# A change to a kernel

A Trainium2 kernel in raw Bass. Each change is traced through the code before it is run; then its result is given, and at the end why.

## The inputs

The reference program's inputs, by name, type and shape:

~~~text
x: float32 [32, 112, 256]
ctx_768: float32 [32, 375, 192]
L0_xattn_Wq: float32 [256, 1024]
L0_xattn_Wkv: float32 [192, 2048]
L0_xattn_Wproj: float32 [1024, 256]
L0_xattn_bproj: float32 [256]
L0_ffn_gate_w: float32 [256, 8]
L0_ffn_gate_up_w: float32 [8, 256, 1024]
L0_ffn_down_w: float32 [8, 512, 256]
~~~

## The kernel

This version passes the check below. Parts that the changes do not touch are left out, as marked.

~~~python
from contextlib import ExitStack
import numpy as np
import concourse.bass as bass
from concourse import mybir
from concourse.alu_op_type import AluOpType as ALU
F32 = mybir.dt.float32
F32R = mybir.dt.float32r
BF16 = mybir.dt.bfloat16
I32 = mybir.dt.int32
U32 = mybir.dt.uint32
ACT = mybir.ActivationFunctionType
AX = mybir.AxisListType
B, LQ, C = 32, 112, 256
LKV, CTX = 375, 192
H, DK = 16, 64
HD = H * DK
P = 128
NP = B // 2
KT, KR = 3, LKV // 3
# ... lines 20 to 25 stand in the diff
G = 4
E, FF = 8, 512
TOK = B * LQ
CAP = TOK // P * P
assert CAP == TOK
STRIDE = CAP + P
NT = (2 * TOK + E * (P - 1)) // P
assert NT % 4 == 3
# ... lines 34 to 58 stand in the diff
    return sum(it[2] != "V" for it in items)
class Ahead:
    def __init__(self, i):
        self.items = START if i is None else LAST if isinstance(i, int) and i == NP - 1 else PAIR
# ... lines 63 to 65 left out
        self.n0 = base * len(START) + k * len(PAIR)
        self.split0 = base * n_split(START) + k * n_split(PAIR)
        self.v0 = base * (len(START) - n_split(START)) + k * (len(PAIR) - n_split(PAIR))
        self.bank0 = base * len(START) % 2
    def at(self, odd, step):
        return [k for k, it in enumerate(self.items) if it[0] == odd and it[1] == step]
    def find(self, odd, kind, a):
        return [k for k, it in enumerate(self.items) if (it[0], it[2], it[3]) == (odd, kind, a)][0]
    def bank(self, k):
        return (self.bank0 + k) % 2
    def made(self, k):
        return self.n0 + k + 1
    def split(self, k):
        return self.split0 + n_split(self.items[:k + 1])
    def values(self, k):
        return self.v0 + k + 1 - n_split(self.items[:k + 1])
    def split_in_pair_before(self, odd, kind, a):
        k = [n for n, it in enumerate(PAIR) if (it[0], it[2], it[3]) == (odd, kind, a)][0]
        return self.split0 - n_split(PAIR[k + 1:])
# ... lines 85 to 87 left out
def known(v):
    return isinstance(v, int)
def there(v, end):
    return not known(v) or 0 <= v < end
# ... lines 92 to 107 left out
def attention_and_experts(nc, x, ctx_in, Wq, Wkv, Wproj, bproj, gate_w, gate_up_w, down_w, out):
# ... lines 109 to 111 left out
    with ExitStack() as stack:
# ... lines 113 to 116 left out
        def sb(name, shape, dt):
            bytes_ = int(np.prod(shape[1:])) * (2 if dt == BF16 else 4)
            t = nc.alloc_sbuf_tensor_at(name, shape, dt, offset=place["at"])
            place["at"] += (bytes_ + 31) // 32 * 32
            assert place["at"] <= base + size, name
            return t
        def sem(name):
            return stack.enter_context(nc.semaphore(name))
        ident = sb("ident", [P, P], F32)
        before = sb("before", [LQ, LQ], BF16)
# ... lines 127 to 143 left out
        WqL = sb("WqL", [P, 2, HD], F32R)
        WkvH = sb("WkvH", [P, 2 * HD], F32R)
        WkvL = sb("WkvL", [P, 2 * HD], F32R)
        WkvT = sb("WkvT", [P, 2 * HD], F32R)
        WkvU = sb("WkvU", [P, 2 * HD], F32R)
        y_sb = sb("y_sb", [KR, 2, KT, 2 * P], F32)
        yA_h = sb("yA_h", [P, 2, LKE], F32R)
        yA_l = sb("yA_l", [P, 2, LKE], F32R)
        yB = sb("yB", [P, 2, LKE], F32R)
        K_h = sb("K_h", [P, NJ, LKE], F32R)
        K_l = sb("K_l", [P, NJ, LKE], F32R)
# ... lines 155 to 161 stand in the diff
        WpH = sb("WpH", [P, NJ, C], F32R)
        WpL = sb("WpL", [P, NJ, C], F32R)
        gw = sb("gw", [P, 2, E], F32)
        bias = sb("bias", [LQ, C], F32)
# ... lines 166 to 172 stand in the diff
        xT_h = sb("xT_h", [P, 2, 2 * LQ], F32R)
        xT_l = sb("xT_l", [P, 2, 2 * LQ], F32R)
# ... lines 175 to 187 left out
        neg_top = sb("neg_top", [LQ, 1], F32)
# ... lines 189 to 232 left out
        banks = [stack.enter_context(nc.psum_tensor(f"bank{k}", [P, 512], F32)) for k in range(8)]
        S_ps, PT_ps, A_ps, O_ps, C_ps = banks[0:2], banks[2:4], banks[4:6], banks[6], banks[7]
# ... lines 235 to 239 left out
        passed = sem("passed")
# ... lines 241 to 245 left out
        made = sem("made")
        hi_done, lo_done = sem("hi_done"), sem("lo_done")
# ... lines 248 to 257 stand in the diff
        st2, ag2, eps2, rs2, hn_done = sem("st2"), sem("ag2"), sem("eps2"), sem("rs2"), sem("hn_done")
        hnT_made, hnT_done = sem("hnT_made"), sem("hnT_done")
        logits_made, top_neg, gates_done = sem("logits_made"), sem("top_neg"), sem("gates_done")
# ... lines 261 to 288 left out
        def load_expert(eng, e):
            eng.dma_start(Wgu[:, e, 1].bitcast(F32), gate_up_w[e].rearrange("(k p) n -> p k n", p=P)).then_inc(wgu_raw[e], 16)
# ... lines 291 to 403 left out
        def _(pool):
# ... lines 405 to 433 left out
            def norm_x(pair):
                pool.wait_ge(ag1, 2 * pair + 2)
                pool.sem_inc(passed, 1)
                pool.tensor_scalar(std1[:, :, 0], mv1[:, :, 1], EPS, None, ALU.add).then_inc(eps1, 1)
                pool.wait_ge(eps1, pair + 1)
# ... lines 439 to 445 stand in the diff
                    pool.tensor_scalar(xn[:, r, :], x_sb[:, r, :], mv1[:, r, 0:1], std1[:, r, 1:2],
                                       ALU.subtract, ALU.mult).then_inc(xn_done, 1)
            norm_x(0)
# ... lines 449 to 452 left out
            pool.tensor_tensor(wp_lo, raw[:, 1, :], wp_hi.bitcast(F32), ALU.subtract).then_inc(wp_done, 1)
            def scatter(b, slot):
# ... lines 455 to 457 left out
                pool.sem_inc(passed, 1)
# ... lines 459 to 461 left out
            def lo_of_expert(e):
                pool.tensor_tensor(Wgu[:, e, 1], Wgu[:, e, 1].bitcast(F32), Wgu[:, e, 0].bitcast(F32),
                                   ALU.subtract).then_inc(wgu_lo[0], 1)
            def split_expert(e):
                pool.wait_ge(wgu_raw[e], 16)
# ... lines 467 to 475 stand in the diff
                            pool.wait_ge(small_in, 32)
                        if not known(b) or b >= 2:
                            pool.wait_ge(x2_done, b - 1)
                        pool.tensor_tensor(x_bias[:, odd, :], x_res[:, odd, :], bias[:], ALU.add).then_inc(xb_done, 1)
                    if there(b - 2, B):
                        scatter(b - 2, odd)
                    if there(b - 1, B):
                        pool.wait_ge(ag2, b)
                        pool.sem_inc(passed, 1)
# ... lines 485 to 490 left out
                        pool.sem_inc(passed, 1)
                        for k, signal in enumerate((hn_done, hn_twin)):
                            pool.tensor_scalar(hn[:, 1 - odd, k, 0:C], x2[:, 1 - odd, :], mv2[:, 0:1], std2[:, 1:2],
                                               ALU.subtract, ALU.mult).then_inc(signal, 1)
                    if known(i) and i == NP and not odd:
                        pool.wait_ge(wgu_hi, 4)
# ... lines 497 to 502 stand in the diff
                        pool.iota(pad_rows[:, :, C:C + 1], [[P, E], [1, 1]], base=2 * TOK, channel_multiplier=1,
                                  allow_small_or_imprecise_dtypes=True).then_inc(pads_ready, 1)
                    if known(i) and i == NP - 1 and odd:
# ... lines 506 to 512 left out
            def four_tiles(i):
                for k in range(4):
                    t = 4 * i + k
                    if there(t - 1, NT):
                        pool.wait_ge(y_done, t)
                        pool.wait_ge(dest_done, t)
                        pool.sem_inc(passed, 1)
# ... lines 520 to 524 left out
        def _(act):
# ... lines 526 to 528 left out
            def evacuate(a, k):
# ... lines 530 to 532 left out
                if kind == "V":
                    half, t = arg
# ... lines 535 to 539 left out
                elif kind == "yT":
                    slot = 0 if step < 0 else odd
                    dst = (yA_h if arg == 0 else yB)[:, slot, 0:LKV]
                    nc.scalar.copy(dst, src[:, 0:LKV]).then_inc(hi_done, 1)
# ... lines 544 to 546 left out
            def hi_of_experts(first, end):
                for e in range(first, end):
                    act.wait_ge(wgu_raw[e], 16)
                    nc.scalar.copy(Wgu[:, e, 0], Wgu[:, e, 1].bitcast(F32)).then_inc(wgu_hi, 1)
# ... lines 551 to 555 left out
            evacuate(a, 2)
            evacuate(a, 3)
# ... lines 558 to 605 stand in the diff
            act.wait_ge(x2_out[0], 16 * NP)
            act.wait_ge(x2_out[1], 16 * NP + 16)
            act.wait_ge(scattered[0], 32 * NP)
            act.wait_ge(scattered[1], 32 * NP)
            def hi_of_rows(t, slot):
                act.wait_ge(hT_made, t + 1)
                nc.scalar.copy(hT_h[:, slot].rearrange("p k n -> p (k n)"), hT_ps[:, 0:2 * P]).then_inc(hT_hi, 1)
# ... lines 613 to 637 left out
        def _(dve):
            def norm_x(pair):
                dve.wait_ge(x_in, 16 * (pair + 1))
                if not known(pair) or pair > 0:
                    dve.wait_ge(xn_done, 2 * pair)
                for r in range(2):
                    nc.vector.bn_stats(stat1[:, r, :], x_sb[:, r, :]).then_inc(st1, 1)
                for r in range(2):
                    dve.wait_ge(st1, 2 * pair + 1 + r)
                    dve.sem_inc(passed, 1)
                    nc.vector.bn_aggr(mv1[:, r, :], stat1[:, r, :]).then_inc(ag1, 1)
            def low_part(a, k):
                odd, step, kind, arg = a.items[k]
                if kind == "V":
                    return
                src = A_ps[a.bank(k)]
                dve.wait_ge(hi_done, a.split(k))
                if kind == "K":
                    lo, ps, hi = K_l[:, arg, :], src[:, 0:LKE], K_h[:, arg, :]
                elif kind == "q":
                    lo, ps, hi = q_l[:, arg, :], src[:, 0:2 * LQ], q_h[:, arg, :]
                elif kind == "yT":
                    slot = 0 if step < 0 else odd
                    if arg == 0:
                        lo, ps, hi = yA_l[:, slot, 0:LKV], src[:, 0:LKV], yA_h[:, slot, 0:LKV]
                    else:
                        lo, ps, hi = yB[CT:P, slot, 0:LKV], src[CT:P, 0:LKV], yB[CT:P, slot, 0:LKV]
                else:
                    lo, hi = xT_l[:, :, arg * LQ:arg * LQ + LQ], xT_h[:, :, arg * LQ:arg * LQ + LQ]
                    ps = src[:, 0:2 * LQ].rearrange("p (k q) -> p k q", k=2)
                nc.vector.tensor_tensor(lo, ps, hi.bitcast(F32), ALU.subtract).then_inc(lo_done, 1)
# ... lines 669 to 671 left out
            norm_x(0)
            dve.wait_ge(w_hi, 1)
            nc.vector.tensor_tensor(WkvL[:], raw[:, 0, :], WkvH[:].bitcast(F32), ALU.subtract).then_inc(w_lo, 1)
            dve.wait_ge(w_hi, 2)
            nc.vector.tensor_tensor(WkvU[:], raw[:, 1, :], WkvT[:].bitcast(F32), ALU.subtract).then_inc(w_lo, 1)
            low_part(a, 2)
            low_part(a, 3)
            dve.wait_ge(w_hi, 3)
            nc.vector.scalar_tensor_tensor(WqL[:].rearrange("p k n -> p (k n)"), raw[:, 0, :], SCALE,
                                           WqH[:].rearrange("p k n -> p (k n)").bitcast(F32),
# ... lines 682 to 697 stand in the diff
                if not known(b) or b >= 2:
                    dve.wait_ge(x2_out[slot], 16 * i)
                nc.vector.tensor_tensor(x2[:, slot, :], C_ps[0:LQ, 0:C], x_bias[:, slot, :], ALU.add).then_inc(x2_done, 1)
                dve.wait_ge(x2_done, b + 1)
                nc.vector.bn_stats(stat2[:], x2[:, slot, :]).then_inc(st2, 1)
                dve.wait_ge(st2, b + 1)
                if not known(b) or b >= 1:
                    dve.wait_ge(hn_twin, b)
                dve.sem_inc(passed, 1)
                nc.vector.bn_aggr(mv2[:], stat2[:]).then_inc(ag2, 1)
            def lo_of_experts(first, end):
                for e in range(first, end):
                    dve.wait_ge(wgu_hi, e - 1)
                    nc.vector.tensor_tensor(Wgu[:, e, 1], Wgu[:, e, 1].bitcast(F32), Wgu[:, e, 0].bitcast(F32),
                                            ALU.subtract).then_inc(wgu_lo[1], 1)
            def choose(b):
                dve.wait_ge(gates_done, b + 1)
                dve.sem_inc(passed, 1)
                nc.vector.max(top[:], gates[:]).then_inc(top_done, 1)
                dve.wait_ge(top_done, b + 1)
                dve.sem_inc(passed, 1)
                nc.vector.max_index(top_i[:], top[:], gates[:]).then_inc(topi_done, 1)
            def mark(b, slot):
                dve.wait_ge(topi_done, b + 1)
                nc.vector.tensor_copy(top_f[:], top_i[:, 0:2]).then_inc(topf_done, 1)
                nc.vector.tensor_reduce(top_sum[:], top[:, 0:2], AX.X, ALU.add).then_inc(tsum_done, 1)
                dve.wait_ge(topf_done, b + 1)
                nc.vector.tensor_tensor(onehot[:], iota_e[0:LQ, :].unsqueeze(1).to_broadcast([LQ, 2, E]),
                                        top_f[:].unsqueeze(2).to_broadcast([LQ, 2, E]),
                                        ALU.is_equal).then_inc(onehot_done, 1)
                dve.wait_ge(tsum_done, b + 1)
                nc.vector.reciprocal(inv_top[:], top_sum[:]).then_inc(tinv_done, 1)
                dve.wait_ge(onehot_done, b + 1)
                nc.vector.tensor_tensor(chosen[:], onehot[:, 0, :], onehot[:, 1, :], ALU.add).then_inc(chosen_done, 1)
                dve.wait_ge(tinv_done, b + 1)
                nc.vector.tensor_scalar(hn[:, slot, :, C + 1], top[:, 0:2], inv_top[:, 0:1], None, ALU.mult).then_inc(kept, 1)
                if not known(b) or b >= 1:
                    dve.wait_ge(next_dest, b)
                nc.vector.tensor_copy(hn[:, slot, :, C], dest[:]).then_inc(kept, 1)
                nc.vector.tensor_scalar(dest[:], dest[:], float(LQ), None, ALU.add).then_inc(next_dest, 1)
            def assign(b, slot):
                dve.wait_ge(counts_made, b + 1)
                nc.vector.tensor_tensor(bin_at[:], C_ps[0:LQ, 0:E], running[0:LQ, :], ALU.add).then_inc(binat_done, 1)
                dve.wait_ge(binat_done, b + 1)
                nc.vector.tensor_tensor(running[:], C_ps[:, E:2 * E], running[:], ALU.add).then_inc(running_done, 1)
                nc.vector.tensor_tensor(picked[:], onehot[:], bin_at[:].unsqueeze(1).to_broadcast([LQ, 2, E]),
                                        ALU.mult).then_inc(picked_done, 1)
                dve.wait_ge(picked_done, b + 1)
                nc.vector.tensor_reduce(rank2[:], picked[:], AX.X, ALU.add).then_inc(rank_done, 1)
# ... lines 747 to 808 stand in the diff
            def step(ins):
                done[0] += 1
# ... lines 811 to 813 left out
            step(nc.vector.tensor_tensor(pad_row[:], iota_p[:], running[:], ALU.add))
            step(nc.vector.tensor_tensor(t_cmp[:], running[:].unsqueeze(2).to_broadcast([P, E, CAP // P]),
                                         iota_tile[:].unsqueeze(1).to_broadcast([P, E, CAP // P]), ALU.is_gt))
            step(nc.vector.tensor_reduce(n_tiles[:], t_cmp[:], AX.X, ALU.add))
            step(nc.vector.tensor_tensor(t_ee[:], n_tiles[:].unsqueeze(1).to_broadcast([P, E, E]), le_mask[:], ALU.mult))
# ... lines 819 to 866 left out
        def _(pe):
            mm = nc.tensor.matmul
            def split_product(dst, pairs):
                todo = [(w, m) for wh, wl, mh, ml in pairs for w, m in ((wh, mh), (wh, ml), (wl, mh))]
                for n, (w, m) in enumerate(todo):
                    last = mm(dst, w, m, start=n == 0, stop=n == len(todo) - 1)
                return last
            def make(a, k, pair):
                odd, step, kind, arg = a.items[k]
                dst = A_ps[a.bank(k)]
                if not a.first or k >= 2:
                    if k >= 2:
                        if a.items[k - 2][2] == "V":
                            pe.wait_ge(v_done, a.values(k - 2))
                        else:
                            pe.wait_ge(lo_done, a.split(k - 2))
                    else:
                        pe.wait_ge(lo_done, a.split0 - 1 + k)
                slot = 1 - odd
                if kind == "yT":
                    slot = 0 if step < 0 else odd
                    pe.wait_ge(y_in[slot], 32 * (1 if a.first else pair + 2))
                    for t in range(KT):
                        last = nc.tensor.transpose(dst[:, t * KR:t * KR + KR], y_sb[:, slot, t, arg * P:arg * P + P],
                                                   ident[0:KR, 0:KR])
                elif kind == "xT":
                    pe.wait_ge(xn_done, 2 * (0 if a.first else pair + 1) + arg + 1)
                    for t in range(2):
                        last = nc.tensor.transpose(dst[:, t * LQ:t * LQ + LQ], xn[:, arg, t * P:t * P + P],
                                                   ident[0:LQ, 0:LQ])
                elif kind == "K":
                    if arg == 0:
                        pe.wait_ge(lo_done, context_split(a, odd))
                    c = slice(arg * P, arg * P + P)
# ... lines 901 to 907 stand in the diff
                    last = split_product(dst[:, 0:2 * LQ], [(WqH[:, t, c], WqL[:, t, c], xT_h[:, t, :], xT_l[:, t, :])
                                                            for t in range(2)])
                else:
                    half, t = arg
                    if half:
                        slot = odd
                    c = slice(HD + half * 512, HD + half * 512 + 512)
                    last = product_ctx(dst[0:KR, :], c, slot, slice(t * KR, t * KR + KR), False)
                last.then_inc(made, 1)
            def product_ctx(dst, c, slot, rows, weights_stay):
                todo = [(WkvH[:, c], yA_h[:, slot, rows]), (WkvH[:, c], yA_l[:, slot, rows]),
                        (WkvL[:, c], yA_h[:, slot, rows]), (WkvT[:, c], yB[:, slot, rows]),
                        (WkvU[:, c], yB[:, slot, rows])]
                for n, (w, y) in enumerate(todo):
                    last = mm(dst, w if weights_stay else y, y if weights_stay else w,
                              start=n == 0, stop=n == len(todo) - 1)
                return last
            def context_split(a, odd):
                if a.first:
                    return 2
                if odd:
                    return a.split(a.find(0, "yT", 1))
                return a.split_in_pair_before(1, "yT", 1)
            pe.wait_ge(consts, N_CONSTS)
            a = Ahead(None)
            for k in range(len(a.items)):
# ... lines 934 to 1015 stand in the diff
                        last = mm(C_ps[0:LQ, 0:E], hnT[:, t, :], gw[:, t, :], start=t == 0, stop=t == 1)
                    last.then_inc(logits_made, 1)
            def pair(i):
# ... lines 1019 to 1037 stand in the diff
            pe.wait_ge(running_done, B)
            def turn_rows(i, t, slot):
                pe.wait_ge(h_in_ld[slot], 16 * (i + 1))
                for j in range(2):
                    last = nc.tensor.transpose(hT_ps[:, j * P:j * P + P], h_in[:, slot, j * P:j * P + P], ident[:])
                last.then_inc(hT_made, 1)
# ... lines 1044 to 1096 left out
def kernel(**inputs):
# ... lines 1098 to 1101 left out
    for name in _INS:
        a = np.ascontiguousarray(inputs[name])
        arrays[f"in_{name}"] = a
        args.append(nc.dram_tensor(f"in_{name}", a.shape, mybir.dt.from_np(a.dtype), kind="ExternalInput").ap())
# ... lines 1106 to 1109 left out
~~~

## The check

Each version is built for the chip and then run in the instruction-level simulator with its race detector on. The run must end, and the outputs must be finite and agree with the reference within bounds. A version can fail by a data race, a semaphore race, a deadlock, NaN or inf, wrong values, a read of memory that it has not written, or a refusal by the build. The simulator fills memory that was never written with NaN and refuses most reads of bytes that still belong to an earlier tile.

## Change 1, to the kernel above

~~~diff
--- before.py
+++ after.py
@@ -20,6 +20,8 @@
 LKE = LKV + 1
 NJ = HD // P
 HB = H // 2
+HP = H // 2
+HALF = HP // 2
 CT = CTX - P
 EPS = 1e-5
 SCALE = DK ** -0.5
@@ -34,25 +36,23 @@
 IDLE = NT - 2 * TOK // P
 FJ = FF // P
 W = C + 2
-def ahead(odd, step):
-    out = []
-    if step == 0 and odd:
-        out += [("xT", 0), ("xT", 1)]
-    if step % 2 == 1:
-        out.append(("K", step // 2))
-        if odd:
-            out.append(("q", step // 2))
-    if step in (2, 4, 6):
-        out.append(("V", (1, step // 2 - 1)))
-    if step in (10, 12, 14):
-        out.append(("V", (0, step // 2 - 5)))
-    if step == 8:
+def ahead(odd, p):
+    out = [("K", p)]
+    if odd:
+        out.append(("q", p))
+    if p in (1, 2, 3):
+        out.append(("V", (1, p - 1)))
+    if p in (5, 6, 7):
+        out.append(("V", (0, p - 5)))
+    if p in (6, 7) and not odd:
+        out.append(("xT", p - 6))
+    if p == 4:
         out += [("yT", 0), ("yT", 1)]
-    return [(odd, step, kind, a) for kind, a in out]
-PAIR = [it for odd in (0, 1) for s in range(H) for it in ahead(odd, s)]
+    return [(odd, p, kind, a) for kind, a in out]
+PAIR = [it for odd in (0, 1) for p in range(HP) for it in ahead(odd, p)]
 assert len(PAIR) % 2 == 0
-START = [(1, -1, "yT", 0), (1, -1, "yT", 1)] + [
-    it for s in range(H) for it in ahead(1, s) if not (it[2] == "V" and it[3][0] == 1)]
+START = [(1, -1, "yT", 0), (1, -1, "yT", 1), (0, 6, "xT", 0), (0, 7, "xT", 1)] + [
+    it for p in range(HP) for it in ahead(1, p) if not (it[2] == "V" and it[3][0] == 1)]
 LAST = [it for it in PAIR if it[2] not in ("q", "xT", "yT") and not (it[0] and it[2] == "K")
         and not (it[0] and it[2] == "V" and it[3][0] == 0)]
 def n_split(items):
@@ -155,7 +155,7 @@
         q_h = sb("q_h", [P, NJ, 2 * LQ], F32R)
         q_l = sb("q_l", [P, NJ, 2 * LQ], F32R)
         V = sb("V", [KR, KT, HD], F32)
-        prob = sb("prob", [LQ, 2, LKV], F32)
+        prob = sb("prob", [LQ, 2, 2, LKV], F32)
         probT = sb("probT", [KR, 2, KT * LQ], F32)
         x_sb = sb("x_sb", [LQ, 2, C], F32)
         assert place["at"] >= shared_from + (E - 1) * 2 * 2 * 2 * FF * 4
@@ -166,7 +166,9 @@
         neg_max = sb("neg_max", [LQ, 2], F32)
         row_sum = sb("row_sum", [LQ, 2, HB], F32)
         inv_sum = sb("inv_sum", [LQ, HB], F32)
-        O_sb = sb("O_sb", [LQ, HD], F32)
+        inv_wide = sb("inv_wide", [LQ, HB * DK], F32)
+        inv_rows = sb("inv_rows", [P, HALF * LQ], F32)
+        O_now = sb("O_now", [P, HALF * LQ], F32)
         OT_h = sb("OT_h", [P, NJ, LQ], F32R)
         OT_l = sb("OT_l", [P, NJ, LQ], F32R)
         xn = sb("xn", [LQ, 2, C], F32)
@@ -248,10 +250,11 @@
         v_done = sem("v_done")
         scores_made, max_done, exp_done = sem("scores_made"), sem("max_done"), sem("exp_done")
         probT_made = sem("probT_made")
-        probT_even, probT_odd = sem("probT_even"), sem("probT_odd")
+        probT_first, probT_second = sem("probT_first"), sem("probT_second")
         pv_made = sem("pv_made")
         inv_done, O_done = sem("inv_done"), sem("O_done")
-        OT_made, OT_hi, OT_lo = sem("OT_made"), sem("OT_hi"), sem("OT_lo")
+        inv_small, inv_turned, inv_out = sem("inv_small"), sem("inv_turned"), sem("inv_out")
+        OT_hi, OT_lo = sem("OT_hi"), sem("OT_lo")
         proj_made, x2_done, x2_out = sem("proj_made"), sem("x2_done"), [sem("x2_out0"), sem("x2_out1")]
         st1, ag1, eps1, rs1, xn_done = sem("st1"), sem("ag1"), sem("eps1"), sem("rs1"), sem("xn_done")
         xb_done = sem("xb_done")
@@ -439,7 +442,7 @@
                 pool.tensor_tensor(std1[:, :, 1], std1[:, :, 0], minus_half[:, 0:2], ALU.pow).then_inc(rs1, 1)
                 if not known(pair) or pair > 0:
                     a = Ahead(pair - 2 if not known(pair) or pair > 1 else None)
-                    pool.wait_ge(made, a.made(a.find(1, "xT", 1)))
+                    pool.wait_ge(made, a.made(a.find(0, "xT", 1)))
                 pool.wait_ge(rs1, pair + 1)
                 pool.sem_inc(passed, 1)
                 for r in range(2):
@@ -467,9 +470,21 @@
                 pool.tensor_copy(Wgu[:, e, 0], Wgu[:, e, 1].bitcast(F32)).then_inc(wgu_hi0, 1)
                 pool.wait_ge(wgu_hi0, e + 1)
                 lo_of_expert(e)
+            def split_O(n, half, b):
+                pool.wait_ge(O_done, n + 1)
+                if not known(b) or b >= 1:
+                    pool.wait_ge(proj_made, b)
+                pool.sem_inc(passed, 1)
+                hi = OT_h[:, HALF * half:HALF * half + HALF, :].rearrange("p j q -> p (j q)")
+                lo = OT_l[:, HALF * half:HALF * half + HALF, :].rearrange("p j q -> p (j q)")
+                pool.tensor_copy(hi, O_now[:]).then_inc(OT_hi, 1)
+                pool.wait_ge(OT_hi, n + 1)
+                pool.tensor_tensor(lo, O_now[:], hi.bitcast(F32), ALU.subtract).then_inc(OT_lo, 1)
             def pair(i):
                 for odd in (0, 1):
                     b = 2 * i + odd
+                    if there(b - 1, B):
+                        split_O(2 * b - 1, 1, b - 1)
                     if there(b, B):
                         pool.wait_ge(xres_in[odd], 16 * (i + 1))
                         if known(b) and b == 0:
@@ -497,6 +512,8 @@
                         lo_of_expert(5)
                     if not odd and (not known(i) or i + 1 < NP):
                         norm_x(i + 1)
+                    if there(b, B):
+                        split_O(2 * b, 0, b)
                     if known(i) and i == NP - 1 and not odd:
                         split_expert(0)
                         pool.wait_ge(idle_out, 16 * IDLE)
@@ -558,48 +575,55 @@
             hi_of_weight(WqH[:].rearrange("p k n -> p (k n)"), 0, 2, SCALE)
             for k in range(4, len(a.items)):
                 evacuate(a, k)
+            def weights_of(g, p, r):
+                head = 2 * p + r
+                act.wait_ge(max_done, 2 * g + r + 1)
+                if not known(g) or g >= 2:
+                    act.wait_ge(probT_made, 2 * (g - 2) + r + 1)
+                nc.scalar.activation(prob[:, p % 2, r, :], S_ps[r][0:LQ, 0:LKV], ACT.Exp,
+                                     bias=neg_max[:, r:r + 1],
+                                     accum_out=row_sum[:, head // HB, head % HB:head % HB + 1]).then_inc(exp_done, 1)
+            def copy_inverses(n):
+                act.wait_ge(inv_turned, n + 1)
+                if not known(n) or n >= 1:
+                    act.wait_ge(O_done, n)
+                nc.scalar.copy(inv_rows[:], C_ps[:, 0:HALF * LQ]).then_inc(inv_out, 1)
             def pair(i):
                 a = Ahead(i) if there(i, NP) else None
                 for odd in (0, 1):
                     b = 2 * i + odd
-                    for s in range(H):
-                        g = H * b + s
-                        items = a.at(odd, s) if a else []
-                        short = items[:1] if s in (0, 8) else []
-                        for k in short:
+                    for p in range(HP):
+                        g = HP * b + p
+                        items = a.at(odd, p) if a else []
+                        if there(g, B * HP):
+                            weights_of(g, p, 0)
+                        for k in items[:1]:
                             evacuate(a, k)
-                        if there(g, B * H):
-                            act.wait_ge(max_done, g + 1)
+                        if there(g - 1, B * HP):
+                            act.wait_ge(probT_made, 2 * (g - 1) + 1)
                             if not known(g) or g >= 2:
-                                act.wait_ge(probT_made, g - 1)
-                            nc.scalar.activation(prob[:, s % 2, :], S_ps[s % 2][0:LQ, 0:LKV], ACT.Exp,
-                                                 bias=neg_max[:, s % 2:s % 2 + 1],
-                                                 accum_out=row_sum[:, s // HB, s % HB:s % HB + 1]).then_inc(exp_done, 1)
-                        for k in items[len(short):1]:
+                                act.wait_ge(pv_made, g - 1)
+                            nc.scalar.copy(probT[:, 0, :], PT_ps[0][0:KR, 0:KT * LQ]).then_inc(probT_first, 1)
+                        if there(g, B * HP):
+                            weights_of(g, p, 1)
+                        for k in items[1:3]:
                             evacuate(a, k)
-                        if s % 2 == 1 and there(g - 1, B * H):
-                            act.wait_ge(probT_made, g)
-                            if not known(g) or g >= 3:
-                                act.wait_ge(pv_made, g - 2)
-                            nc.scalar.copy(probT[:, 0, :], PT_ps[0][0:KR, 0:KT * LQ]).then_inc(probT_even, 1)
-                        if known(i) and i == NP and not odd and s == 1:
-                            act.wait_ge(pv_made, B * H)
-                            for e in range(4, E):
-                                load_expert(act, e)
-                        if s in (3, 11) and there(b - (s == 3), B):
-                            half = s == 3
-                            n = 2 * (b - half) + half
-                            act.wait_ge(OT_made, n + 1)
-                            nc.scalar.copy(OT_h[:, 4 * half:4 * half + 4, :].rearrange("p j q -> p (j q)"),
-                                           C_ps[:, 0:4 * LQ]).then_inc(OT_hi, 1)
-                        for k in items[1:]:
+                        if p == 0 and there(b - 1, B):
+                            copy_inverses(2 * b - 1)
+                        if p == 4 and there(b, B):
+                            copy_inverses(2 * b)
+                        for k in items[3:]:
                             evacuate(a, k)
-                        if s == 13 and there(b - 1, B):
+                        if p == 6 and there(b - 1, B):
                             act.wait_ge(top_neg, b)
                             nc.scalar.activation(gates[:], C_ps[0:LQ, 0:E], ACT.Exp,
                                                  bias=neg_top[:, 0:1]).then_inc(gates_done, 1)
-                        if known(i) and i == NP and not odd and s in (3, 13):
-                            hi_of_experts(*((2, 7) if s == 3 else (7, E)))
+                        if known(i) and i == NP and not odd and p == 0:
+                            act.wait_ge(pv_made, B * HP)
+                            for e in range(4, E):
+                                load_expert(act, e)
+                        if known(i) and i == NP and not odd and p in (1, 6):
+                            hi_of_experts(*((2, 7) if p == 1 else (7, E)))
             over_pairs(act, pair)
             act.wait_ge(plan, N_PLAN)
             act.wait_ge(counts_made, B)
@@ -682,16 +706,20 @@
                                            ALU.mult, ALU.subtract).then_inc(w_lo, 1)
             for k in range(4, len(a.items)):
                 low_part(a, k)
-            def invert_sums(n, k):
+            def invert_sums(n, half):
                 dve.wait_ge(exp_done, HB * n + HB)
-                nc.vector.reciprocal(inv_sum[:], row_sum[:, k, :]).then_inc(inv_done, 1)
-            def normalise(n, k):
-                dve.wait_ge(inv_done, n + 1)
-                dve.wait_ge(pv_made, HB * n + HB)
-                nc.vector.tensor_tensor(O_sb[:, k * 512:k * 512 + 512].rearrange("p (h d) -> p h d", h=HB),
-                                        O_ps[0:LQ, :].rearrange("p (h d) -> p h d", h=HB),
-                                        inv_sum[:].unsqueeze(2).to_broadcast([LQ, HB, DK]),
-                                        ALU.mult).then_inc(O_done, 1)
+                if not known(n) or n >= 1:
+                    dve.wait_ge(inv_turned, n)
+                nc.vector.reciprocal(inv_sum[:], row_sum[:, half, :]).then_inc(inv_small, 1)
+                dve.wait_ge(inv_small, n + 1)
+                nc.vector.tensor_copy(inv_wide[:].rearrange("p (h d) -> p h d", h=HB),
+                                      inv_sum[:].unsqueeze(2).to_broadcast([LQ, HB, DK])).then_inc(inv_done, 1)
+            def normalise(n):
+                dve.wait_ge(inv_out, n + 1)
+                dve.wait_ge(pv_made, HALF * n + HALF)
+                if not known(n) or n >= 1:
+                    dve.wait_ge(OT_lo, n)
+                nc.vector.tensor_tensor(O_now[:], O_ps[:, 0:HALF * LQ], inv_rows[:], ALU.mult).then_inc(O_done, 1)
             def residual(i, b, slot):
                 dve.wait_ge(proj_made, b + 1)
                 dve.wait_ge(xb_done, b + 1)
@@ -747,62 +775,59 @@
                 dve.wait_ge(rank_done, b + 1)
                 nc.vector.scalar_tensor_tensor(bin_row[:, slot, :], top_f[:], float(STRIDE), rank2[:],
                                                ALU.mult, ALU.add).then_inc(row_done, 1)
+            def most(g, r):
+                dve.wait_ge(scores_made, 2 * g + r + 1)
+                nc.vector.tensor_reduce(neg_max[:, r:r + 1], S_ps[r][0:LQ, 0:LKV],
+                                        AX.X, ALU.max, negate=True).then_inc(max_done, 1)
             def pair(i):
                 a = Ahead(i) if there(i, NP) else None
                 for odd in (0, 1):
                     b = 2 * i + odd
-                    for s in range(H):
-                        g = H * b + s
-                        if s == 2 and there(b - 1, B):
-                            normalise(2 * b - 1, 1)
-                        if s == 10 and there(b, B):
-                            normalise(2 * b, 0)
-                        if there(g, B * H):
-                            dve.wait_ge(scores_made, g + 1)
-                            nc.vector.tensor_reduce(neg_max[:, s % 2:s % 2 + 1], S_ps[s % 2][0:LQ, 0:LKV],
-                                                    AX.X, ALU.max, negate=True).then_inc(max_done, 1)
-                        if s == 15 and there(b - 1, B):
-                            mark(b - 1, 1 - odd)
-                        if s == 1 and there(b - 1, B):
+                    for p in range(HP):
+                        g = HP * b + p
+                        if p == 0 and there(b - 1, B):
                             invert_sums(2 * b - 1, 1)
-                        if s == 9 and there(b, B):
+                        if p == 4 and there(b, B):
                             invert_sums(2 * b, 0)
-                        if s == 1 and there(b - 2, B):
+                        if there(g, B * HP):
+                            for r in range(2):
+                                most(g, r)
+                        if p == 1 and there(b - 1, B):
+                            normalise(2 * b - 1)
+                        if p == 5 and there(b, B):
+                            normalise(2 * b)
+                        if p == 2 and there(b - 2, B):
                             assign(b - 2, odd)
-                        items = a.at(odd, s) if a else []
+                        if p == 3 and there(b - 1, B):
+                            residual(i, b - 1, 1 - odd)
+                        if p == 7 and there(b - 1, B):
+                            choose(b - 1)
+                        items = a.at(odd, p) if a else []
                         for k in items[:1]:
                             low_part(a, k)
-                        if s % 2 == 0 and there(g - 1, B * H):
-                            dve.wait_ge(probT_made, g)
-                            if not known(g) or g >= 3:
-                                dve.wait_ge(pv_made, g - 2)
-                            nc.vector.tensor_copy(probT[:, 1, :], PT_ps[1][0:KR, 0:KT * LQ]).then_inc(probT_odd, 1)
-                        if s in (3, 11) and there(b - (s == 3), B):
-                            half = int(s == 3)
-                            dve.wait_ge(OT_hi, 2 * (b - half) + half + 1)
-                            nc.vector.tensor_tensor(OT_l[:, 4 * half:4 * half + 4, :].rearrange("p j q -> p (j q)"),
-                                                    C_ps[:, 0:4 * LQ],
-                                                    OT_h[:, 4 * half:4 * half + 4, :].rearrange("p j q -> p (j q)").bitcast(F32),
-                                                    ALU.subtract).then_inc(OT_lo, 1)
-                        if known(i) and i == NP and not odd and s == 3:
+                        if there(g - 1, B * HP):
+                            dve.wait_ge(probT_made, 2 * (g - 1) + 2)
+                            if not known(g) or g >= 2:
+                                dve.wait_ge(pv_made, g - 1)
+                            nc.vector.tensor_copy(probT[:, 1, :], PT_ps[1][0:KR, 0:KT * LQ]).then_inc(probT_second, 1)
+                        for k in items[1:3]:
+                            low_part(a, k)
+                        if known(i) and i == NP and not odd and p == 1:
                             lo_of_experts(2, 4)
-                        if s == 5 and there(b - 1, B):
-                            residual(i, b - 1, 1 - odd)
-                            if known(b) and b == B:
-                                lo_of_experts(4, 5)
-                        if s == 8 and there(b - 1, B):
+                        if known(i) and i == NP and not odd and p == 3:
+                            lo_of_experts(4, 5)
+                        if p == 0 and there(b - 2, B):
+                            mark(b - 2, odd)
+                        if p == 1 and not odd and (not known(i) or i + 1 < NP):
+                            norm_x(i + 1)
+                        if p == 5 and there(b - 1, B):
                             dve.wait_ge(hnT_made, b)
                             nc.vector.tensor_copy(hnT[:].rearrange("p k q -> p (k q)"), C_ps[:, 0:2 * LQ]).then_inc(hnT_done, 1)
-                        if s == 12 and not odd and (not known(i) or i + 1 < NP):
-                            norm_x(i + 1)
-                        if there(b - 1, B):
-                            if s == 13:
-                                dve.wait_ge(logits_made, b)
-                                nc.vector.tensor_reduce(neg_top[:], C_ps[0:LQ, 0:E], AX.X, ALU.max,
-                                                        negate=True).then_inc(top_neg, 1)
-                            if s == 14:
-                                choose(b - 1)
-                        for k in items[1:]:
+                        if p == 6 and there(b - 1, B):
+                            dve.wait_ge(logits_made, b)
+                            nc.vector.tensor_reduce(neg_top[:], C_ps[0:LQ, 0:E], AX.X, ALU.max,
+                                                    negate=True).then_inc(top_neg, 1)
+                        for k in items[3:]:
                             low_part(a, k)
             over_pairs(dve, pair)
             done = [0]
@@ -901,7 +926,7 @@
                     last = product_ctx(dst[:, 0:LKE], c, slot, slice(0, LKE), True)
                 elif kind == "q":
                     if arg == 0:
-                        pe.wait_ge(lo_done, a.split(a.find(1, "xT", 1)))
+                        pe.wait_ge(lo_done, a.split(a.find(0, "xT", 1)))
                         if a.first:
                             pe.wait_ge(w_lo, 3)
                     c = slice(arg * P, arg * P + P)
@@ -934,82 +959,94 @@
                 if k == 4:
                     pe.wait_ge(w_lo, 2)
                 make(a, k, None)
-            def scores(a, i, odd, s, g):
-                j, r = s // 2, s % 2
-                if r == 0:
+            def scores(a, odd, p, g):
+                if odd:
+                    pe.wait_ge(lo_done, a.split(a.find(0, "K", p)))
+                else:
+                    pe.wait_ge(lo_done, a.split_in_pair_before(1, "q", p))
+                if not known(g) or g >= 1:
+                    pe.wait_ge(exp_done, 2 * g)
+                q = slice(odd * LQ, odd * LQ + LQ)
+                todo = [(q_h, K_h), (q_h, K_l), (q_l, K_h)]
+                for n, (w, m) in enumerate(todo):
+                    for r in range(2):
+                        rows = slice(r * DK, r * DK + DK)
+                        last = mm(S_ps[r][0:LQ, 0:LKE], w[rows, p, q], m[rows, p, :],
+                                  start=n == 0, stop=n == len(todo) - 1)
+                        if n == len(todo) - 1:
+                            last.then_inc(scores_made, 1)
+            def turn_prob(p, g):
+                pe.wait_ge(exp_done, 2 * g + 2)
+                if not known(g) or g >= 1:
+                    pe.wait_ge(probT_first, g)
+                    pe.wait_ge(probT_second, g)
+                for r in range(2):
+                    for t in range(KT):
+                        last = nc.tensor.transpose(PT_ps[r][0:KR, t * LQ:t * LQ + LQ],
+                                                   prob[:, p % 2, r, t * KR:t * KR + KR], ident[0:LQ, 0:LQ])
+                    last.then_inc(probT_made, 1)
+            def weigh(a, odd, p, g, n):
+                if p == 0:
+                    if not known(n) or n >= 1:
+                        pe.wait_ge(O_done, n)
                     if odd:
-                        pe.wait_ge(lo_done, a.split(a.find(0, "K", j)))
-                    else:
-                        pe.wait_ge(lo_done, a.split_in_pair_before(1, "q", j))
-                if not known(g) or g >= 2:
-                    pe.wait_ge(exp_done, g - 1)
-                rows = slice(r * DK, r * DK + DK)
-                q = slice(odd * LQ, odd * LQ + LQ)
-                split_product(S_ps[r][0:LQ, 0:LKE], [(q_h[rows, j, q], q_l[rows, j, q], K_h[rows, j, :],
-                                                      K_l[rows, j, :])]).then_inc(scores_made, 1)
-            def turn_prob(i, odd, s, g):
-                k, nth = (s - 1) % 2, 8 * (2 * i + odd) + (s - 1) // 2
-                pe.wait_ge(exp_done, g + 1)
-                if not known(g) or g >= 2:
-                    pe.wait_ge(probT_odd if k else probT_even, nth)
-                for t in range(KT):
-                    last = nc.tensor.transpose(PT_ps[k][0:KR, t * LQ:t * LQ + LQ],
-                                               prob[:, k, t * KR:t * KR + KR], ident[0:LQ, 0:LQ])
-                last.then_inc(probT_made, 1)
-            def weigh(a, i, odd, s, g):
-                k, nth, head = s % 2, 8 * (2 * i + odd) + (s - 2) // 2, (s - 2) % H
-                if head % HB == 0:
-                    if not known(g) or g >= HB:
-                        pe.wait_ge(O_done, 2 * (2 * i + odd) + head // HB)
-                    if head:
-                        pe.wait_ge(v_done, a.values(a.find(odd, "V", (1, KT - 1))))
-                    elif odd:
                         pe.wait_ge(v_done, a.values(a.find(0, "V", (0, KT - 1))))
                     else:
                         pe.wait_ge(v_done, a.values_in_pair_before(1, "V", (0, KT - 1)))
-                pe.wait_ge(probT_odd if k else probT_even, nth + 1)
+                if p == HALF:
+                    pe.wait_ge(O_done, n)
+                    pe.wait_ge(v_done, a.values(a.find(odd, "V", (1, KT - 1))))
+                pe.wait_ge(probT_first, g + 1)
+                pe.wait_ge(probT_second, g + 1)
+                c = p % HALF * LQ
                 for t in range(KT):
-                    last = mm(O_ps[0:LQ, head % HB * DK:head % HB * DK + DK], probT[:, k, t * LQ:t * LQ + LQ],
-                              V[:, t, head * DK:head * DK + DK], start=t == 0, stop=t == KT - 1)
+                    for r in range(2):
+                        last = mm(O_ps[r * DK:r * DK + DK, c:c + LQ],
+                                  V[:, t, (2 * p + r) * DK:(2 * p + r) * DK + DK],
+                                  probT[:, r, t * LQ:t * LQ + LQ], start=t == 0, stop=t == KT - 1)
                 last.then_inc(pv_made, 1)
-            def turn_O(half):
-                for j in range(4):
+            def turn_inverses(n):
+                pe.wait_ge(inv_done, n + 1)
+                for j in range(HALF):
                     last = nc.tensor.transpose(C_ps[:, j * LQ:j * LQ + LQ],
-                                               O_sb[:, (4 * half + j) * P:(4 * half + j) * P + P], ident[0:LQ, 0:LQ])
-                last.then_inc(OT_made, 1)
-            def after_attention(b, s, odd):
-                if s == 1 and there(b - 2, B):
+                                               inv_wide[:, j * P:j * P + P], ident[0:LQ, 0:LQ])
+                last.then_inc(inv_turned, 1)
+            def after_attention(b, p, odd):
+                if p == 0 and there(b - 1, B):
+                    if not known(b) or b >= 2:
+                        pe.wait_ge(gates_done, b - 1)
+                    turn_inverses(2 * b - 1)
+                if p == 1 and there(b - 2, B):
                     pe.wait_ge(chosen_done, b - 1)
                     pe.wait_ge(gates_done, b - 1)
+                    if there(b - 1, B):
+                        pe.wait_ge(inv_out, 2 * b)
                     mm(C_ps[0:LQ, 0:E], before[:], chosen[:], start=True, stop=True)
                     mm(C_ps[:, E:2 * E], ones[:], chosen[:], start=True, stop=True).then_inc(counts_made, 1)
-                if s == 3 and there(b - 1, B):
-                    pe.wait_ge(O_done, 2 * b)
+                if p == 2 and there(b - 1, B):
+                    pe.wait_ge(OT_lo, 2 * b)
+                    pe.wait_ge(inv_out, 2 * b)
                     if not known(b) or b >= 2:
                         pe.wait_ge(running_done, b - 1)
-                    turn_O(1)
-                if s == 5 and there(b - 1, B):
-                    pe.wait_ge(OT_lo, 2 * b)
                     if known(b) and b == 1:
                         pe.wait_ge(wp_done, 2)
                     split_product(C_ps[0:LQ, 0:C], [(OT_h[:, j, :], OT_l[:, j, :], WpH[:, j, :], WpL[:, j, :])
                                                     for j in range(NJ)]).then_inc(proj_made, 1)
-                if s == 8 and there(b - 1, B):
+                if p == 4 and there(b, B):
+                    if not known(b) or b >= 1:
+                        pe.wait_ge(x2_done, b)
+                    turn_inverses(2 * b)
+                if p == 5 and there(b - 1, B):
                     pe.wait_ge(x2_done, b)
+                    if there(b, B):
+                        pe.wait_ge(inv_out, 2 * b + 1)
                     pe.wait_ge(hn_done, b)
                     for t in range(2):
                         last = nc.tensor.transpose(C_ps[:, t * LQ:t * LQ + LQ], hn[:, 1 - odd, 0, t * P:t * P + P],
                                                    ident[0:LQ, 0:LQ])
                     last.then_inc(hnT_made, 1)
-                if s == 11 and there(b, B):
-                    pe.wait_ge(O_done, 2 * b + 1)
-                    if not known(b) or b >= 1:
-                        pe.wait_ge(hnT_done, b)
-                    turn_O(0)
-                if s == 13 and there(b - 1, B):
+                if p == 6 and there(b - 1, B):
                     pe.wait_ge(hnT_done, b)
-                    if there(b, B):
-                        pe.wait_ge(OT_lo, 2 * b + 1)
                     if known(b) and b == 1:
                         pe.wait_ge(small_in, 32)
                     for t in range(2):
@@ -1019,19 +1056,22 @@
                 a = Ahead(i) if there(i, NP) else None
                 for odd in (0, 1):
                     b = 2 * i + odd
-                    for s in range(H):
-                        g = H * b + s
-                        if there(g, B * H):
-                            scores(a, i, odd, s, g)
-                        items = a.at(odd, s) if a else []
+                    for p in range(HP):
+                        g = HP * b + p
+                        if there(g, B * HP):
+                            scores(a, odd, p, g)
+                        items = a.at(odd, p) if a else []
                         for k in items[:1]:
                             make(a, k, i)
-                        if there(g - 1, B * H):
-                            turn_prob(i, odd, s, g - 1)
-                        after_attention(b, s, odd)
-                        if there(g - 2, B * H):
-                            weigh(a, i, odd, s, g - 2)
-                        for k in items[1:]:
+                        if there(g - 1, B * HP):
+                            turn_prob((p - 1) % HP, g - 1)
+                        for k in items[1:3]:
+                            make(a, k, i)
+                        after_attention(b, p, odd)
+                        if there(g - 1, B * HP):
+                            n = 2 * b + (p - 1) // HALF
+                            weigh(a, odd, (p - 1) % HP, g - 1, n)
+                        for k in items[3:]:
                             make(a, k, i)
             over_pairs(pe, pair)
             pe.wait_ge(plan, N_PLAN)
~~~

### Trace

**1. Hunks, in order.**
- Constants HP=8, HALF=4. `ahead(odd, p)` now lists work per head pair; PAIR, START and LAST are rebuilt from it.
- `prob` becomes [LQ,2,2,LKV]. `O_sb` goes; `inv_wide`, `inv_rows`, `O_now` come.
- Semaphores: `probT_first/second`, `inv_small`, `inv_turned`, `inv_out`; `OT_made` goes.
- Pool: `norm_x` looks for xT under odd 0; new `split_O` writes `OT_h`, `OT_l`.
- ACT: `weights_of`, `copy_inverses`, steps over p.
- DVE: `invert_sums`, `normalise`, `most`, moved `mark`, `norm_x`, `choose`, `residual`.
- PE: `scores` for both heads, `turn_prob`, `weigh` (O_ps transposed), `turn_inverses`, and a new C_ps order.

**2. Scores and softmax.** `scores` waits `exp_done >= 2*g`, so both exps of the previous step have left S_ps[0:2]. Rows 0-63 go to S_ps[0] and rows 64-127 to S_ps[1]: different row tiles, different banks. `neg_max` is rewritten only after `scores_made`, hence after those exps. `prob[:, p % 2, r]` is reused at g after `probT_made >= 2*(g-2)+r+1`, exactly the reader of that slot. Closed.

**3. probT and O_ps.** `turn_prob` for g waits for g copies on both semaphores, and the copies for g-1 wait `pv_made >= g-1`, the last weigh that read probT. In `weigh`, two groups interleave in one bank, r=0 on partitions 0-63 and r=1 on 64-127. Do their starts clear each other? The Trainium skill's PSUM page says that a first matmul clears bits only in the quadrants it writes, so they do not. At p=0 and p=4 PE waits `O_done >= n`. For b=1, p=4 (called at step 5) n=3, and `normalise(2)` supplies it. The column base p%4*112 ends at 448, inside the bank.

**4. Inverse layout.** Head 2j+r of a half is at columns (2j+r)*64 of `inv_wide`; the transpose puts it on partitions r*64.. of block j, which matches `O_ps[r*DK..., c]`. `inv_wide` is rewritten after `inv_turned >= n`, `inv_rows` after `O_done >= n`, `O_now` after `OT_lo >= n`. `normalise` has one PSUM input, and Pool reads `O_now` from SBUF, so the operands suit their engines.

**5. C_ps order.** Step 0 waits `gates_done >= b-1`; step 1 `inv_out >= 2b`; step 2 `OT_lo`, `inv_out`, `running_done`; step 4 `x2_done >= b`; step 5 `inv_out >= 2b+1` and `x2_done`; step 6 `hnT_done`. For b=1, step 0 has no gates wait. Could it overwrite `turn_inverses(0)` before ACT reads it? `inv_done >= 2` comes from DVE after `normalise(0)` waited `inv_out >= 1`; that orders it.

**6. Possible cycle through Pool.** PE step 2 needs `OT_lo >= 2b`, so Pool needs `O_done >= 2b`, from DVE at step 1. That needs ACT's `copy_inverses` at step 0 and the weigh at step 0. All are earlier, so no cycle shows. The x loads that feed DVE's earlier `norm_x` are in left-out lines.

**7. Prepared items and A_ps.** `make` alternates between two banks and must wait until item k-2 has been evacuated. For k >= 2 it looks at the kind of item k-2. For k < 2 the unchanged line is `pe.wait_ge(lo_done, a.split0 - 1 + k)`. This assumes that both last items of the preceding list are split items: for k=0 count split0-1 must be the second-last item, for k=1 split0 the last.

In the old list V sat at steps 10, 12, 14 and K, q at 15, so the list ended K7, q7 and the line held. In the new list `ahead(1, 7)` gives `("K", 7)`, `("q", 7)`, `("V", (0, 2))`. Both PAIR and START now end K7, q7, V.

**8. Numbers for pair 0.** START: 2 yT, 2 xT, 8 K, 8 q, 2 yT, 3 V = 25 items, 22 of them split. Indices 22, 23, 24 are K7, q7, V. In bank terms `(bank0+k)%2`: K7 in 0, q7 in 1, V in 0. Pair 0 has bank0 = 25%2 = 1, so its item 0 (K(0), even, p=0) writes A_ps[1], the bank of q7. Its wait is `lo_done >= 22-1+0 = 21`. q7 is the 22nd split; count 21 is K7. The bank's readers, ACT's copy of q7 and DVE's subtraction for q7, are therefore not covered.

**9. Does another wait cover it?** Before item 0 PE issues `scores(g=0)`, which waits `split_in_pair_before(1, "q", 0)`, an early count, and no exp at g=0. Item V in START waits on K7 (`lo_done` 21) again. `K` with arg 0 waits `context_split`, the count of the last yT, also earlier. Nothing asks for `v_done` or for `lo_done` 22. `turn_prob` and `weigh` for g-1 do not exist at g=0, and would come after item 0 in any case.

**10. A later pair, for example i=1.** The lines give the same gap. `exp_done >= 2*g` covers ACT's second exp of step 7, but ACT evacuates q7 after it through `items[1:3]`. The `weigh` of step 7 waits `probT_second`, which DVE issues before `low_part` of q7. So K(0) of the next pair can again enter q7's bank while ACT or DVE reads it.

**11. The k=1 case.** Item 1 reuses V's bank and waits `lo_done >= split0`, not `v_done`. It is K(1) at step 1, after `scores` waited for step 0's exps, which ACT runs after V's copy. In effect that one is covered by queue order.

**12. Other places.** `mark(b-2)` at step 0 precedes counts at step 1 and `assign` at step 2, and `choose(b-1)` at step 7 follows its reads of `top`. V half 0 is replaced from step 5, after the weigh of pair 3 at step 4. Net growth is 3000+5632-4096 = 4536 bytes; the full total is in left-out lines and cannot be formed.

**13. Weighing.** The missing order on A_ps exists on every pass from the first pair on: a TensorE write into a bank that ScalarE and VectorE may still be reading. A race detector would meet it at item 0 of pair 0, ahead of any numeric comparison. No printed line points to an earlier deadlock or refusal. The forecast is a data race on the PSUM bank A_ps[1], between `make` of K(0) and the evacuation of q7.

Verdict before the run: it fails with a data race (chance of passing: 5 in 100).

### Result

The version failed with a data race.

~~~text
PsumBankConflict: PSUM bank conflict (core 0): PE WRITE(bank5) and the earlier Activation READ(bank5) both use PSUM bank 5, partitions 0-31, and nothing orders them: the earlier instruction is Activation instruction #27 and engine PE is only synchronized with Activation instructions through #26.
Prior Instruction I-1157 : ACT TensorCopy wait:S[made]>=24 out=[dt.float32r@q_h_77_set+1568:[[1792, 128], [1, 224]]] in=[dt.float32@bank5_set:[[512, 128], [1, 224]]]  update:S[hi_done]++1
Current Instruction I-3835 :  PE Matmult wait:S[lo_done]>=16 out=[dt.float32@bank5_set:[[512, 128], [1, 376]]] in=[dt.float32r@yA_h_72_set+376:[[752, 128], [1, 376]], dt.float32r@WkvH_67_set:[[2048, 128], [1, 128]]] start_tensor_calc=True stop_tensor_calc=False tile_size=(128, 128) tile_position=(0, 0) 
~~~

## Trying a fix

Steps 7 to 9 found it. ACT's `made>=24` is START item 23, q7; PE's `lo_done>=16` is K(0)'s context wait; both use bank5, `A_ps[1]`. Item 0 must await q7's subtraction, `split0`; item 1 must await V's copy, `v0`, the same slip in step 11.

~~~diff
--- before.py
+++ after.py
@@ -907,5 +907,8 @@
                             pe.wait_ge(lo_done, a.split(k - 2))
                     else:
-                        pe.wait_ge(lo_done, a.split0 - 1 + k)
+                        if k == 0:
+                            pe.wait_ge(lo_done, a.split0)
+                        else:
+                            pe.wait_ge(v_done, a.v0)
                 slot = 1 - odd
                 if kind == "yT":
~~~

Item 0 now waits for DVE's last subtraction of the preceding list, which itself follows ACT's copy of q7; item 1 waits for the last V copy. Both counts come from work queued before the new pair, so no cycle appears. The patch takes no memory. The risk is a fault hidden behind this early race, chiefly in the moved `norm_x`, the inverse turns or the expert loads, whose left-out waits cannot be checked. Chance of passing: 77 in 100.

The patched version passed the check.

The run confirms that with the patch the reported conflict is gone and that no further fault stops the check; the patched version was not run on a chip. Of the two waits only that of item 0 bears on the reported conflict; by step 11, item 1 was already ordered after V's copy through the wait for the exps. The waits of the inverse turns, which the risk above counts among left-out lines, are printed in `turn_inverses` and `after_attention`. The patch cures the fault. The head-pair change stays whole. Item 0 gives up only the overlap with q7's evacuation, which was the race. The wait of item 1 was not tested alone, and that V's copy raises `v_done` rests on left-out lines of `evacuate`.

## Why change 1 failed

The deciding rule is the Trainium skill's PSUM page: a TensorE write and a ScalarE read in one bank and quadrant at once raise `PSUM_COLLISION`, and the read returns wrong data. Before the change, the unchanged wait in `make` was protected by the old list ending, two split items, so that `lo_done` alone counted the last user of each bank. The missing order would harm a chip whenever the two accesses overlap, and also if K(0) is written before q7 has been read, since q7's product is then lost (timing not run).

The trace in hindsight. The forecast of a data race was right, by the real cause. Steps 7 and 8 decided it, and step 9 rightly found no other wait that covers it. The result confirms the ACT reader. It does not show the DVE reader or the later pairs of step 10.

Step 12 is false in one number: "4536 bytes". `sb` rounds each buffer to 32 bytes, so `prob` grows from 3008 to 6016 and the net growth is 4544.

Step 11 rests on the left-out lines of `evacuate` for its claim that ACT copies V. The patched version adds a direct `v_done` wait to that indirect order.

The patched version's pass settles the doubts of steps 2 to 6 for the check only.

To carry over. When a work list that feeds alternating PSUM banks is reordered, recheck every wait that crosses from the end of one list to the start of the next: which semaphore the last two items now raise, and to what count.
